# A change to a kernel

A Trainium2 kernel in raw Bass. Each change is traced through the code before it is run; then its result is given, and at the end why.

## The inputs

From the reference program:

~~~python
kernel_name = 'mk_xattn_ffn_d2_seqx_r4_824b05'
~~~

The reference program's inputs, by name, type and shape:

~~~text
x: float32 [16, 100, 256]
ctx_1024: float32 [16, 361, 256]
L0_xattn_Wq: float32 [256, 256]
L0_xattn_bq: float32 [256]
L0_xattn_Wk: float32 [256, 256]
L0_xattn_bk: float32 [256]
L0_xattn_Wv: float32 [256, 256]
L0_xattn_bv: float32 [256]
L0_xattn_Wo: float32 [256, 256]
L0_xattn_bo: float32 [256]
L0_ffn_gate_w: float32 [8, 256]
L0_ffn_expert_bias: float32 [8]
L0_ffn_w_up: float32 [8, 352, 256]
L0_ffn_w_down: float32 [8, 256, 352]
L0_ffn_shared_w_up: float32 [352, 256]
L0_ffn_shared_w_down: float32 [256, 352]
L1_xattn_W_q: float32 [256, 256]
L1_xattn_W_k: float32 [256, 256]
L1_xattn_W_v: float32 [256, 256]
L1_xattn_W_o: float32 [256, 256]
L1_ffn_weight: float32 [256, 256]
L1_ffn_bias: float32 [256]
~~~

## The kernel

This version passes the check below. Parts that the changes do not touch are left out, as marked.

~~~python
import concourse.bass as bass
from concourse import mybir
from contextlib import ExitStack
F32 = mybir.dt.float32
BF16 = mybir.dt.bfloat16
I32 = mybir.dt.int32
ALU = mybir.AluOpType
ACT = mybir.ActivationFunctionType
AX = mybir.AxisListType
BATCH, TOK, KEYS, DM = 16, 100, 361, 256
NH, HD = 16, 16
P = 128
KC = DM // P
HPC = P // HD
ROWS = NH * TOK
NT = -(-ROWS // P)
LAST_ROWS = ROWS - (NT - 1) * P
NG = -(-NT // 2)
KCH = [(c * P, min(P, KEYS - c * P)) for c in range(-(-KEYS // P))]
NKC = len(KCH)
KPAD = NKC * P
VW = HD + 1
HALF0 = HPC * TOK
SEAM = HALF0 // P
# ... lines 25 to 27 left out
HPG = 4
NGR = NH // HPG
GP = HPG * HD
GROWS = HPG * TOK
PIECES = GROWS // P
REST = GROWS - PIECES * P
HALF = 2 * PIECES
TOPK_ROUNDS = 4
NE, HID = 8, 352
HCH = [(c * P, min(P, HID - c * P)) for c in range(-(-HID // P))]
NHC = len(HCH)
HPADDED = NHC * P
PER_UP = 5
UPS = [range(x, min(x + PER_UP, NE * NHC)) for x in range(0, NE * NHC, PER_UP)]
BLK = 32
NB = DM // BLK
FP6_MAX = 7.5
ROUND_TO_GRID = 1.5 * 2.0 ** 20
GONE = -1.0e30
PICKED = 1.0e30
TICKS = 4 * NG
CG = 32
PER_Q = P // CG
SECOND = 4
NQ = NH // PER_Q
# ... lines 53 to 55 left out
    def __init__(self, off):
        self.off, self.par = off, off % 2
    def n(self, per_batch, more=0):
        return self.off * per_batch + more
class Step:
    def __init__(self, off):
        self.off = off
    def batch(self, lag):
        b = self.off - lag
        return Batch(b) if 0 <= b < BATCH else None
FIRST_STEP, LAST_STEP = -1, 18
def step_has(off, lag):
    return 0 <= off - lag < BATCH
def wait(eng, sem, value):
    if value > 0:
        eng.wait_ge(sem, value)
class Bank:
    def __init__(self, full, free, plan, first=()):
        self.full, self.free, self.plan = full, free, plan
        self.first = [(u, -1) for u in first]
    def uses(self, step):
        if callable(self.plan):
            return self.plan(step)
        return self.first if step.off == FIRST_STEP and self.first else self.plan
# ... lines 80 to 88 left out
    def wait_free(self, eng, step, use):
        wait(eng, self.free, self.before(step, use))
    def wait_full(self, eng, step, use):
        wait(eng, self.full, self.before(step, use) + 1)
    def wait_read(self, eng, step, use):
        wait(eng, self.free, self.before(step, use) + 1)
def attention_ffn_kernel(nc, a, out):
    with ExitStack() as ctx:
        def sb(name, shape, dt=F32):
            return ctx.enter_context(nc.sbuf_tensor(name, shape, dt))
        def sem(name):
            return ctx.enter_context(nc.semaphore(name))
        WNAMES = ["wq0", "wk0", "wv0", "wo0", "wq1", "wk1", "wv1", "wo1"]
        W = {n: sb(n + "_sb", [P, KC, DM]) for n in WNAMES}
# ... lines 103 to 116 left out
        X = [sb(f"Xin{q}", [TOK, DM]) for q in (0, 1)]
# ... lines 118 to 123 left out
        XN = [sb(f"XN{n}", [TOK, DM]) for n in range(4)]
        XNT = [sb(f"XNT{n}", [P, KC, TOK]) for n in range(4)]
        QT = sb("QT", [P, KC, TOK])
# ... lines 127 to 132 left out
        KP, KS = sb("KP", [P, KC, KEYS]), sb("KS", [P, KC, KEYS])
        QR = sb("QR", [P, 2, KC, TOK])
        NR = 5
        R = [sb(f"R{n}", [P, KEYS]) for n in range(NR)]
        E = [sb(f"E{n}", [P, KEYS]) for n in range(4)]
        ER = [sb(f"ER{n}", [P, KEYS]) for n in range(2)]
        WT = [sb(f"WT{n}", [P, KPAD]) for n in range(2)]
# ... lines 140 to 156 left out
        XE = sb("XE", [TOK, NE, DM], BF16)
        XET = sb("XET", [P, NE, KC, TOK], BF16)
        HR = [sb(f"HR{n}", [P, PER_UP, TOK], BF16) for n in range(3)]
        H2 = sb("H2", [P, NE * NHC, TOK], BF16)
        WQW = [x.rearrange("p c k -> p (c k)")[:, 0:KC * DM] for x in (KP[:, :, :], KS[:, :, :], K1[1][:, :, :])]
# ... lines 162 to 164 left out
        QW = [sb(f"QW{n}", [TOK, DM]) for n in range(4)]
        def pb(name):
            return ctx.enter_context(nc.psum_tensor(name, [P, 512], F32))
        S0 = [pb("S0a"), pb("S0b")]
        S1 = pb("S1")
        TB = pb("TB")
# ... lines 171 to 173 left out
        PA, PB = pb("PA"), pb("PB")
# ... lines 175 to 199 left out
        LAST_AT = 2
        def pt0_of(k):
            if k == LAST_AT:
                return (NT - 1, 1)
            return (k // 2 - 2, 0) if k % 2 and k > 3 else None
        LATER = {6: 2, 7: 4, 8: 4, 9: 4, 10: 4, 11: 4, 12: 4}
        def begins(b, t):
            if b == BATCH - 2:
                later = LATER.get(t, 0)
            else:
                later = 2 if b == BATCH - 1 else 0
            return TICKS * (b + 2) + SECOND + 2 * t + later
        TILE_AT = {begins(b, t): (t, b) for b in range(BATCH) for t in range(NT)}
        def second(st, k, behind):
            at = TILE_AT.get(TICKS * st.off + k - behind)
            return (at[0], st.off - at[1]) if at else None
        def s1_of(st, k):
            return second(st, k, 0)
        def e1_of(st, k):
            return second(st, k, 1)
        def pt1_of(st, k):
            return second(st, k, 2)
        def on_act(st, n):
            return FIRST_STEP < st.off < BATCH
        def place(n):
            return n // 3
        def alone(b):
            return b.off + 2 >= BATCH
# ... lines 228 to 242 left out
        A = Bank(sem("bank_a_full"), sem("bank_a_read"), plan_a, ("k0a", "q0", "k0b", "v0_1"))
        B = Bank(sem("bank_b_full"), sem("bank_b_read"), plan_b, ("xn0T", "v0_0", "v0_2"))
        T = Bank(sem("bank_t_full"), sem("bank_t_read"), plan_t)
        def rows_of(t):
            return LAST_ROWS if t == NT - 1 else P
        def quads_of(t):
            done = lambda u: (ROWS if u == NT - 1 else (u + 1) * P) // (PER_Q * TOK)
            return range(done(t - 1) if t else 0, done(t))
        def place_of(t):
            return 2 * (t // HALF) + t % 2, t % HALF // 2
        def tail_shift(st):
            return 4 if st.off > BATCH else 0
        def turned(C):
            return C[0:TOK, 0:NQ * P].rearrange("p (h d) -> p h d", h=NH)
        def turn(t):
            return NR - 1 if t == NT - 1 else t % (NR - 1)
        def r_of(t):
            return R[turn(t)]
        def nb0_of(t):
            return nb0[0:rows_of(t), turn(t):turn(t) + 1]
        def s1_bank(b, t):
            return S0[0] if alone(b) and alt(b, t) else S1
        def turn_bank(use, b, t):
            return S0[1] if use == "pt1" and alone(b) and alt(b, t) else TB
        def alt(b, t):
            return (b.par + t) % 2
        def ebuf(b, t):
            return (b.par + t // 2) % 2 * 2 + t % 2
        EARLY_SP = [("wk0", W["wk0"]), ("ident", ident)]
        EARLY_ACT = [("wq0", W["wq0"]), ("bk0", bk0), ("groupmask", groupmask), ("bq0", bq0)]
        N_EARLY = len(EARLY_SP) + len(EARLY_ACT)
        LATE = [("wo0", W["wo0"]), ("wq1", W["wq1"]), ("wk1", W["wk1"]), ("wv1", W["wv1"]),
                ("wo1", W["wo1"]), ("bv0", bv0), ("bo0", bo0), ("bff", bff), ("ebias", ebias), ("gate", gate_w),
                ("rope_c", rope_c), ("rope_s", rope_s), ("headmask", headmask)]
        N_LATE = len(LATE) + 3
        N_ZEROED = 1
        MOE_STAGES = 4
        CASTS = [(0, 6), (0, 14), (0, 22), (1, 6)]
        EH, EA = NE // 2, 2
        GRID = {17: range(0, 3), 18: range(3, 5), 19: range(5, 7), 21: range(7, 10)}
        FIRST_UP = 16
        DOWNS = {18: (0,), 19: (1,), 20: (2,), 21: (3, 4)}
        stage_up = PT1[:, :, :].rearrange("p c r -> p (c r)")[:, 0:KC * EH * HID].rearrange("p (c e h) -> p c e h", c=KC, e=EH)
        stage_down = PT1[:, :, :].rearrange("p c r -> p (c r)")[:, 0:EH * NHC * DM].rearrange("p (e c n) -> p e c n", e=EH, c=NHC)
        def run_steps(eng, step):
            for j in range(FIRST_STEP, LAST_STEP + 1):
                step(Step(j))
        def on_grid(eng, link, linked, marks, bufs, n, cols, ready, ops):
# ... lines 291 to 322 left out
            def load(dst, name, s):
                src = a[name]
                if dst.shape[0] == P and len(dst.shape) == 3:
                    src = src.rearrange("(c p) n -> p c n", p=P)
                sp.dma_start(dst, src).then_inc(s, 16)
            def settle():
                sp.sem_inc(sp_settled, 1)
# ... lines 330 to 392 left out
        STAGED = [KC * 16, 2 * KC * 16, 2 * KC * 16 + 2 * EH * 16, 2 * KC * 16 + 4 * EH * 16]
        @block.tensor
        def _(pe):
            def mm(o, l, r, start=True, stop=True):
                return nc.tensor.matmul(o, l, r, start=start, stop=stop)
            def settle():
                pe.sem_inc(pe_settled, 1)
            def project(rhs_of, lhs_of, o):
                for c in range(KC):
                    last = mm(o, lhs_of(c), rhs_of(c), start=(c == 0), stop=(c == KC - 1))
                return last
# ... lines 404 to 450 left out
            def turn_back(b, C, CT, ready, done):
                pe.wait_ge(ready, b.n(1, 1))
                for q in range(NQ):
                    last = nc.tensor.transpose(C[0:TOK, q * P:(q + 1) * P], CT[:, q, :], ident[:, :])
                last.then_inc(done, 1)
            def transposed(bank, ps, st, use, src, n=TOK):
                bank.wait_free(pe, st, use)
                for c in range(KC):
                    last = nc.tensor.transpose(ps[:, c * TOK:(c + 1) * TOK], src[:, c * P:(c + 1) * P], ident[0:n, 0:n])
                last.then_inc(bank.full, 1)
            def keys(bank, ps, st, use, w, m, cx):
                bank.wait_free(pe, st, use)
                return project(lambda c: cx[:, c, :], lambda c: W[w][:, c, m * P:(m + 1) * P], ps[:, 0:KEYS])
            def values(bank, ps, st, use, w, c, cx):
                bank.wait_free(pe, st, use)
                k0, kn = KCH[c]
                return project(lambda k: W[w][:, k, :], lambda k: cx[:, k, k0:k0 + kn], ps[0:kn, 0:DM])
            def transposes0(st, k):
                t, lag = pt0_of(k)
                b = st.batch(lag)
                if b:
                    pe.wait_ge(w0_ready, b.n(NT, t + 1))
                    transposes(st, ("pt0", t), b, WT[alt(b, t)], rows_of(t))
# ... lines 474 to 537 left out
            def queries0(st, prep):
                B.wait_read(pe, st, "xn0T")
                A.wait_free(pe, st, "q0")
                for m in range(KC):
                    last = project(lambda c: XNT[0][:, c, :], lambda c: W["wq0"][:, c, m * P:(m + 1) * P], PA[:, m * TOK:(m + 1) * TOK])
                last.then_inc(A.full, 1)
# ... lines 544 to 554 left out
                    values(B, PB, st, "v0_0", "wv0", 0, ctxT).then_inc(B.full, 1)
                if k == 27:
                    keys(A, PA, st, "k0b", "wk0", 1, ctxT).then_inc(A.full, 1)
                    values(B, PB, st, "v0_2", "wv0", 2, ctxT).then_inc(B.full, 1)
                    values(A, PA, st, "v0_1", "wv0", 1, ctxT).then_inc(A.full, 1)
            def work(st, k):
                prep, att0, mid, att1, tail = (st.batch(x) for x in (-1, 0, 1, 2, 3))
                if mid:
                    if k == 0:
                        if st.off == 1:
                            pe.wait_ge(late_loaded, 16 * N_LATE)
                        pe.wait_ge(ctx1_loaded, mid.n(16, 16))
                        keys(A, PA, st, "k1a", "wk1", 0, ctxT1).then_inc(A.full, 1)
                    if k == 1:
                        keys(B, PB, st, "k1b", "wk1", 1, ctxT1).then_inc(B.full, 1)
                    if k == 4:
                        turn_back(mid, C0, CT0, ct0_ready, c0_turned)
                if st.off == FIRST_STEP:
                    first_projections(st, k)
                    return
                if prep and k == 5:
                    pe.wait_ge(ctx_loaded, prep.n(16, 16))
                    values(B, PB, st, "v0_0", "wv0", 0, ctxT).then_inc(B.full, 1)
                if mid:
                    if k == 5:
                        values(A, PA, st, "v1_0", "wv1", 0, ctxT1).then_inc(A.full, 1)
                        pe.wait_ge(cx0_ready, mid.n(1, 1))
                        transposed(B, PB, st, "cx0T", CX0[:, :, :].rearrange("p h d -> p (h d)"))
                    if k == 6:
                        B.wait_read(pe, st, "cx0T")
                        B.wait_free(pe, st, "out0")
                        project(lambda c: W["wo0"][:, c, :], lambda c: CXT0[:, c, :], PB[0:TOK, 0:DM]).then_inc(B.full, 1)
                        values(A, PA, st, "v1_1", "wv1", 1, ctxT1).then_inc(A.full, 1)
                    if k == 9:
                        pe.wait_ge(xn_ready[1], mid.n(1, 1))
                        transposed(A, PA, st, "xn1T", XN[1])
                    if k == 10:
                        A.wait_read(pe, st, "xn1T")
                        B.wait_free(pe, st, "gate")
                        project(lambda c: gate_w[:, c, :], lambda c: XNT[1][:, c, :], PB[0:TOK, 0:NE]).then_inc(B.full, 1)
                        A.wait_free(pe, st, "sh_up")
                        for h in range(NHC):
                            last = project(lambda c: XNT[1][:, c, :], lambda c: sw_up[:, c, h * P:(h + 1) * P], PA[:, h * TOK:(h + 1) * TOK])
                        last.then_inc(A.full, 1)
                if prep and k == 7:
                    values(B, PB, st, "v0_2", "wv0", 2, ctxT).then_inc(B.full, 1)
                if tail:
                    d = tail_shift(st)
                    if k == 5 + d:
                        turn_back(tail, C1, CT1, ct1_ready, c1_turned)
                    if k == 7 + d:
                        pe.wait_ge(cx1_ready, tail.n(1, 1))
                        transposed(A, PA, st, "cx1T", CX1[:, :, :].rearrange("p h d -> p (h d)"))
                    if k == 8 + d:
                        A.wait_read(pe, st, "cx1T")
                        B.wait_free(pe, st, "out1")
                        project(lambda c: W["wo1"][:, c, :], lambda c: CXT1[:, c, :], PB[0:TOK, 0:DM]).then_inc(B.full, 1)
                if prep:
                    if k == 8:
                        keys(A, PA, st, "k0a", "wk0", 0, ctxT).then_inc(A.full, 1)
                    if k == 13:
                        keys(A, PA, st, "k0b", "wk0", 1, ctxT).then_inc(A.full, 1)
                    if k == 13:
                        pe.wait_ge(xn_ready[0], prep.n(1, 1))
                        transposed(B, PB, st, "xn0T", XN[0])
                    if k == 11:
                        values(A, PA, st, "v0_1", "wv0", 1, ctxT).then_inc(A.full, 1)
                    if k == 14:
                        queries0(st, prep)
                if mid:
                    if k in (15, 16):
                        half = k - 15
                        bank, ps = ((A, PA), (B, PB))[half]
                        bank.wait_free(pe, st, f"xeT{half}")
                        pe.wait_ge((xe0_ready, xe1_ready)[half], mid.n(1, 1))
                        if half == 0:
                            pe.wait_ge(xe0p_ready, mid.n(1, 1))
                        o = ps[:, :].bitcast(BF16)
                        for e in range(EH):
                            for c in range(KC):
                                n = e * KC + c
                                last = nc.tensor.transpose(o[:, n * TOK:(n + 1) * TOK], XE[:, half * EH + e, c * P:(c + 1) * P],
                                                           ident16[0:TOK, 0:TOK])
                        last.then_inc(bank.full, 1)
                    if k == 14:
                        values(B, PB, st, "v1_2", "wv1", 2, ctxT1).then_inc(B.full, 1)
                    if k == 17:
                        B.wait_free(pe, st, "moe")
                        pe.wait_ge(hs_ready, mid.n(1, 1))
                        for h, (_, hn) in enumerate(HCH):
                            mm(PB[0:TOK, 0:DM], HS2[0:hn, h, :], sw_down[0:hn, h, :], start=(h == 0), stop=False)
                    for u in DOWNS.get(k, ()):
                        expert_down(st, u)
                if mid:
                    if k == 26:
                        pe.wait_ge(xn_ready[2], mid.n(1, 1))
                        transposed(A, PA, st, "xn2T", XN[2])
                    if k == 27:
                        A.wait_read(pe, st, "xn2T")
                        A.wait_free(pe, st, "q1")
                        for m in range(KC):
                            last = project(lambda c: XNT[2][:, c, :], lambda c: W["wq1"][:, c, m * P:(m + 1) * P], PA[:, m * TOK:(m + 1) * TOK])
                        last.then_inc(A.full, 1)
                if tail:
                    if k == 24:
                        pe.wait_ge(xd_ready, tail.n(1, 1))
                        transposed(B, PB, st, "xqT", QW[3])
                    if k == 25:
                        B.wait_read(pe, st, "xqT")
                        B.wait_free(pe, st, "ff")
                        project(lambda c: w_ff_q[:, c, :], lambda c: XNT[3][:, c, :], PB[0:TOK, 0:DM]).then_inc(B.full, 1)
            def step(st):
                prep, att0, mid, att1, tail = (st.batch(x) for x in (-1, 0, 1, 2, 3))
                if st.off == 1:
                    pe.wait_ge(wff_rounded, 1)
                    for kc in range(KC):
                        for m in range(KC):
                            last = nc.tensor.transpose(S1[:, (kc * KC + m) * P:(kc * KC + m + 1) * P],
                                                       WQW[3][:, m * DM + kc * P:m * DM + (kc + 1) * P], ident[:, :])
                    last.then_inc(wff_full, 1)
                if st.off == 2:
                    pe.wait_ge(wff_ready, 1)
                for k in range(TICKS):
                    if k % 4 == 2:
                        if k // 4 == NG - 1:
                            if prep:
                                A.wait_read(pe, st, "k0a" if st.off == FIRST_STEP else "k0b")
                                scores0(prep, (0, 1))
                        elif att0:
                            t = 2 * (k // 4 + 1)
# ... lines 685 to 713 left out
        def _(act):
            def read(bank, st, use, pairs, func=ACT.Copy):
                bank.wait_full(act, st, use)
                for n, (dst, src, bias) in enumerate(pairs):
                    last = nc.scalar.activation(dst, src, func if bias is None else ACT.Identity, **({} if bias is None else {"bias": bias}))
                last.then_inc(bank.free, 1)
            def read_tokens(bank, ps, st, use, dst, bias=None):
                if bias is None:
                    read(bank, st, use, [(dst[:, :, :], ps[:, 0:KC * TOK].rearrange("p (c n) -> p c n", c=KC), None)])
                else:
                    read(bank, st, use, [(dst[:, c, :], ps[:, c * TOK:(c + 1) * TOK], bias[:, c:c + 1]) for c in range(KC)])
            def read_values(bank, ps, st, use, V, c):
                kn = KCH[c][1]
                read(bank, st, use, [(V[0:kn, c, :, 0:HD], ps[0:kn, 0:DM].rearrange("p (h d) -> p h d", h=NH), None)])
# ... lines 728 to 739 left out
            def exp_rest(b, t):
                n = rows_of(t)
                act.wait_ge(r_ready, b.n(NT, t + 1))
                wait(act, w0_ready, b.n(NT, t - 1))
                nc.scalar.activation(ER[alt(b, t)][0:n, :], r_of(t)[0:n, :], ACT.Exp, bias=nb0_of(t)).then_inc(er_ready, 1)
            def row_sum(n, b, x):
                nc.scalar.activation(XN[n][:, :], x, ACT.Copy, accum_out=rowsum[:, n:n + 1]).then_inc(sum_ready[place(n)], 1)
            def row_squares(n, b, x, count):
                act.wait_ge(mean_ready[place(n)], count)
                nc.scalar.activation(XN[n][:, :], x, ACT.Square, bias=minus_mean[:, n:n + 1], accum_out=sqsum[:, n:n + 1]).then_inc(sq_ready[place(n)], 1)
            def square(st, u):
                A.wait_read(act, st, f"up{u}")
                nc.scalar.activation(H2[:, UPS[u][0]:UPS[u][-1] + 1, :], HR[u % 3][:, 0:len(UPS[u]), :], ACT.Square).then_inc(h_ready, 1)
# ... lines 753 to 765 left out
                    read_values(B, PB, st, "v0_0", V0[prep.par], 0)
                if k == 27:
                    read(A, st, "k0b", [(K0[prep.par][:, 1, :], PA[:, 0:KEYS], bk0[:, 1:2])])
                    read_values(B, PB, st, "v0_2", V0[prep.par], 2)
                    read_values(A, PA, st, "v0_1", V0[prep.par], 1)
            def work(st, k):
                if st.off == FIRST_STEP:
                    first_projections(st, k)
                    return
                prep, att0, mid, att1, tail = (st.batch(x) for x in (-1, 0, 1, 2, 3))
                hidden = lambda x: PA[:, 0:NHC * TOK].rearrange("p (c n) -> p c n", c=NHC)
                if mid:
                    if k == 0:
                        wait(act, k1_ready, mid.n(KC))
                        read(A, st, "k1a", [(KP[:, 0, :], PA[:, 0:KEYS], None)])
                    if k == 1:
                        read(B, st, "k1b", [(KP[:, 1, :], PB[:, 0:KEYS], None)])
                    if k == 3:
                        act.wait_ge(c0_full, mid.n(1, 1))
                        nc.scalar.activation(CT0[:, :, :].rearrange("p q n -> p (q n)"), C0[:, 0:NQ * TOK], ACT.Copy).then_inc(ct0_ready, 1)
                if prep and k == 5:
                    read_values(B, PB, st, "v0_0", V0[prep.par], 0)
                if mid:
                    if k == 5:
                        read_values(A, PA, st, "v1_0", V1[mid.par], 0)
                        read_tokens(B, PB, st, "cx0T", CXT0, bv0)
                    if k == 6:
                        read_values(A, PA, st, "v1_1", V1[mid.par], 1)
                    if k == 9:
                        read_tokens(A, PA, st, "xn1T", XNT[1])
                    if k == 10:
                        wait(act, gates_ready, mid.n(1))
                        if tail:
                            act.wait_ge(cx1_ready, tail.n(1, 1))
                        B.wait_full(act, st, "gate")
                        nc.scalar.activation(gexp, PB[0:TOK, 0:NE], ACT.Exp, scale=-1.0).then_inc(B.free, 1)
                        wait(act, hs_ready, mid.n(1))
                        read(A, st, "sh_up", [(HS[:, :, :], hidden(0), None)], ACT.Relu)
                if tail and k == 4 + tail_shift(st):
                    act.wait_ge(c1_full, tail.n(1, 1))
                    nc.scalar.activation(CT1[:, :, :].rearrange("p q n -> p (q n)"), C1[:, 0:NQ * TOK], ACT.Copy).then_inc(ct1_ready, 1)
                if prep and k == 7:
                    read_values(B, PB, st, "v0_2", V0[prep.par], 2)
                if tail and k == 7 + tail_shift(st):
                    read_tokens(A, PA, st, "cx1T", CXT1)
                if tail and on_act(st, 3):
                    if k == 9:
                        B.wait_read(act, st, "out1")
                        row_sum(3, tail, X3[:, :])
                    if k == 10:
                        row_squares(3, tail, X3[:, :], tail.n(1, 1))
                if prep and on_act(st, 0):
                    if k == 9:
                        act.wait_ge(x_loaded, prep.n(16, 16))
                        row_sum(0, prep, X[prep.par][:, :])
                    if k == 11:
                        row_squares(0, prep, X[prep.par][:, :], prep.n(1))
                if prep:
                    if k == 8:
                        read(A, st, "k0a", [(K0[prep.par][:, 0, :], PA[:, 0:KEYS], bk0[:, 0:1])])
                    if k == 13:
                        read(A, st, "k0b", [(K0[prep.par][:, 1, :], PA[:, 0:KEYS], bk0[:, 1:2])])
                    if k == 13:
                        read_tokens(B, PB, st, "xn0T", XNT[0])
                    if k == 11:
                        read_values(A, PA, st, "v0_1", V0[prep.par], 1)
                    if k == 14:
                        wait(act, qb0_ready, prep.n(KC))
                        read_tokens(A, PA, st, "q0", QT, bq0)
                if mid:
                    if k == FIRST_UP:
                        hidden_units(st, 0)
                    if k in (15, 16):
                        half = k - 15
                        bank, ps = ((A, PA), (B, PB))[half]
                        read(bank, st, f"xeT{half}", [(XET[:, half * EH:(half + 1) * EH, :, :].rearrange("p e c n -> p (e c n)"),
                                                     ps[:, :].bitcast(BF16)[:, 0:EH * KC * TOK], None)])
                    if k == 14:
                        read_values(B, PB, st, "v1_2", V1[mid.par], 2)
                    if k == 13:
                        act.wait_ge(gates_ready, mid.n(1, 1))
                        for e in range(EA):
                            last = nc.scalar.activation(XE[:, e, :], XN[1][:, :], ACT.Copy, scale=gates[:, e:e + 1])
                        last.then_inc(xe0_ready, 1)
                    if FIRST_UP <= k < FIRST_UP + len(UPS) - 1:
                        hidden_units(st, k - FIRST_UP + 1)
                    if k == FIRST_UP + 3:
                        square(st, len(UPS) - 2)
                    if k == FIRST_UP + 4:
                        square(st, len(UPS) - 1)
                if mid:
                    if k == 26:
                        read_tokens(A, PA, st, "xn2T", XNT[2])
                    if k == 27:
                        wait(act, qb1_ready, mid.n(KC))
                        read(A, st, "q1", [(QR[:, 0, :, :].rearrange("p c n -> p (c n)"), PA[:, 0:KC * TOK], None)])
                if tail and k == 24:
                    read_tokens(B, PB, st, "xqT", XNT[3])
                if (st.off, k) in CASTS:
                    part = CASTS.index((st.off, k))
                    act.wait_ge(moe_staged, STAGED[part])
                    es = slice((part % 2) * EH, (part % 2) * EH + EH)
                    if part < 2:
                        for c in range(KC):
                            last = nc.scalar.activation(w_up[:, c, es, 0:HID], stage_up[:, c], ACT.Copy)
                    else:
                        nc.scalar.activation(w_down[:, es, 0:2, :], stage_down[:, :, 0:2, :], ACT.Copy)
                        last = nc.scalar.activation(w_down[0:HCH[2][1], es, 2, :], stage_down[0:HCH[2][1], :, 2, :], ACT.Copy)
                    last.then_inc(moe_cast, 1)
                if st.off == 1 and k == 1:
                    act.wait_ge(wff_full, 1)
                    nc.scalar.activation(w_ff_q[:, :, :], S1[:, 0:KC * DM].rearrange("p (c n) -> p c n", c=KC), ACT.Copy).then_inc(wff_ready, 1)
            def exp_all(b, t):
                n, q = rows_of(t), alt(b, t)
                act.wait_ge(nb0_ready, b.n(NT, t + 1))
                act.wait_ge(s0_read, b.n(NT, t + 1))
                wait(act, w0_ready, b.n(NT, t - 2 if t < 3 else t - 3))
                nc.scalar.activation(E[ebuf(b, t)][0:n, :], S0[q][0:n, 0:KEYS], ACT.Exp, bias=nb0_of(t)).then_inc(e0_ready, 1)
            def step(st):
                prep, att0, mid, att1, tail = (st.batch(x) for x in (-1, 0, 1, 2, 3))
                if st.off == 1:
                    act.wait_ge(late_loaded, 16 * N_LATE)
                for k in range(TICKS):
                    if k == 0 and mid:
                        exp_rest(mid, NT - 1)
                    if k >= 4 and k % 4 < 2 and att0:
                        exp_rest(att0, 2 * (k // 4 - 1) + k % 4)
                    if k % 4 == 1 and att0:
                        for t in range(k // 4 * 2, min(k // 4 * 2 + 2, NT)):
# ... lines 895 to 897 left out
                        read_weights(st, ("pt0", pt0_of(k)[0]), st.batch(pt0_of(k)[1]), PT0, pt0_of(k)[0])
                    if pt1_of(st, k) and st.batch(pt1_of(st, k)[1]):
                        read_weights(st, ("pt1", pt1_of(st, k)[0], st.off - pt1_of(st, k)[1]), st.batch(pt1_of(st, k)[1]), PT1, pt1_of(st, k)[0])
                    if e1_of(st, k) and st.batch(e1_of(st, k)[1]):
                        t, b = e1_of(st, k)[0], st.batch(e1_of(st, k)[1])
                        n, q = rows_of(t), alt(b, t)
                        act.wait_ge(nb1_ready, b.n(NT, t + 1))
                        nc.scalar.activation(E1[q][0:n, 0:KEYS], s1_bank(b, t)[0:n, 0:KEYS], ACT.Exp, bias=nb1[0:n, t:t + 1]).then_inc(e1_ready, 1)
            for name, dst in EARLY_ACT:
                src = a[name]
                if name == "wq0":
                    src = src.rearrange("(c p) n -> p c n", p=P)
                act.dma_start(dst[:], src).then_inc(early_loaded, 16)
            act.wait_ge(c_cleared, 1)
            nc.scalar.activation(rec0[0:1, 0:1], C0[0:1, 0:1], ACT.Exp)
            act.wait_ge(zeroed, N_ZEROED)
            act.wait_ge(early_loaded, 16 * N_EARLY)
            run_steps(act, step)
        @block.vector
        def _(dve):
            chain = [0]
            def link(ins):
                chain[0] += 1
                ins.then_inc(dve_chain, 1)
                return chain[0]
            def linked(n):
                dve.wait_ge(dve_chain, n)
            def settle():
                dve.sem_inc(dve_settled, 1)
            marks = {}
            def layer_stats(x, n):
                marks["s", n] = link(nc.vector.bn_stats(stats[:, n, :], x))
            def layer_mv(n):
                linked(marks["s", n])
                nc.vector.bn_aggr(mv[:, n, :], stats[:, n, :]).then_inc(mv_ready[n], 1)
            def reciprocals(b, C, rec, ready, key):
                dve.wait_ge(ready, b.n(1, 1))
                marks[key] = link(nc.vector.reciprocal(rec[:, :], turned(C)[:, :, HD]))
            def normalise(C, CX, rec, ready, key):
                linked(marks[key])
                nc.vector.tensor_tensor(CX[:, :, :], turned(C)[:, :, 0:HD],
                                        rec[:, :].unsqueeze(2).to_broadcast([TOK, NH, HD]), ALU.mult).then_inc(ready, 1)
            def side(st, h):
                prep, att0, mid, att1, tail = (st.batch(x) for x in (-1, 0, 1, 2, 3))
                if tail:
                    d = 2 * tail_shift(st)
                    if h == 12 + d:
                        reciprocals(tail, C1, rec1, c1_turned, "r1")
                    if h == 13 + d:
                        normalise(C1, CX1, rec1, cx1_ready, "r1")
                    if h == 17 + d:
                        B.wait_full(dve, st, "out1")
                        nc.vector.tensor_tensor(X3[:, :], PB[0:TOK, 0:DM], X2[tail.par][:, :], ALU.add).then_inc(B.free, 1)
                    if h == 18 + d:
                        B.wait_read(dve, st, "out1")
                        if not on_act(st, 3):
                            layer_stats(X3[:, :], 3)
                    if h == 19 + d and not on_act(st, 3):
                        layer_mv(3)
                    if h == 20 + d and st.off == LAST_STEP:
                        dve.wait_ge(rstd_ready, 1)
                        nc.vector.tensor_scalar(XN[3][:, :], X3[:, :], mv[:, 3, 0:1], rstd[:, 3:4], ALU.subtract, ALU.mult).then_inc(xn_ready[3], 1)
                    if h == 25 + d:
                        dve.wait_ge(xn_ready[3], tail.n(1, 1))
                        marks["q"] = link(nc.vector.tensor_reduce(qs[0:TOK, 0, 0:NB], XN[3][:, :].rearrange("p (b k) -> p b k", k=BLK),
                                                                  AX.X, ALU.max, apply_absolute_value=True))
                    if h == 26 + d:
                        linked(marks["q"])
                        marks["q"] = link(nc.vector.tensor_scalar(qs[0:TOK, 1, 0:NB], qs[0:TOK, 0, 0:NB], 1.0 / FP6_MAX, 1e-30, ALU.mult, ALU.max))
                    if h == 27 + d:
                        linked(marks["q"])
                        nc.vector.reciprocal(qs[0:TOK, 2, 0:NB], qs[0:TOK, 1, 0:NB]).then_inc(scale_ready, 1)
                    if h == 35 and st.off == LAST_STEP:
                        dve.wait_ge(scale_ready, tail.n(1, 1))
                        inv = qs[0:TOK, 2, 0:NB].unsqueeze(2).to_broadcast([TOK, NB, BLK])
                        nc.vector.tensor_tensor(QW[0][:, :].rearrange("p (b k) -> p b k", k=BLK), XN[3][:, :].rearrange("p (b k) -> p b k", k=BLK),
                                                inv, ALU.mult).then_inc(y_ready, 1)
                    if h == 32 + d // 2:
                        dve.wait_ge(y_ready, tail.n(1, 1))
                        marks["q"] = link(nc.vector.tensor_scalar(QW[1][:, :].bitcast(I32), QW[0][:, :].bitcast(I32),
                                                                  0x7F800000, None, ALU.bitwise_and))
                    if h == 34 + d // 2:
                        linked(marks["q"])
                        nc.vector.tensor_scalar(QW[1][:, :], QW[1][:, :], 1.0, None, ALU.max).then_inc(binade_ready, 1)
                    if 40 <= h < 47 and not att0:
                        if h == 40:
                            dve.wait_ge(binade_ready, tail.n(1, 1))
                        joined_grid(h - 40)
                    if h == 54:
                        B.wait_full(dve, st, "ff")
                        dve.wait_ge(x3b_ready, tail.n(1, 1))
                        dve.wait_ge(stored, tail.n(16, 16))
                        nc.vector.tensor_tensor(X4[tail.par][:, :], PB[0:TOK, 0:DM], X3[:, :], ALU.add).then_inc(B.free, 1)
                    if h == 55:
                        B.wait_read(dve, st, "ff")
                        dve.sem_inc(x4_ready, 1)
                if mid:
                    if h == 9:
                        reciprocals(mid, C0, rec0, c0_turned, "r0")
                    if h == 10:
                        normalise(C0, CX0, rec0, cx0_ready, "r0")
                    if h == 13:
                        B.wait_full(dve, st, "out0")
                        dve.wait_ge(xb_ready, mid.n(1, 1))
                        nc.vector.tensor_tensor(X1[:, :], PB[0:TOK, 0:DM], X[mid.par][:, :], ALU.add).then_inc(B.free, 1)
                    if h == 14:
                        B.wait_read(dve, st, "out0")
                        dve.sem_inc(x1_ready, 1)
                        layer_stats(X1[:, :], 1)
                    if h == 15:
                        layer_mv(1)
                    if h == 44:
                        B.wait_full(dve, st, "moe")
                        nc.vector.tensor_tensor(X2[mid.par][:, :], PB[0:TOK, 0:DM], X1[:, :], ALU.add).then_inc(B.free, 1)
                    if h == 45:
                        B.wait_read(dve, st, "moe")
                        layer_stats(X2[mid.par][:, :], 2)
                    if h == 46:
                        layer_mv(2)
                if prep and not on_act(st, 0):
                    if h == 16:
                        dve.wait_ge(x_loaded, prep.n(16, 16))
                        layer_stats(X[prep.par][:, :], 0)
                    if h == 17:
                        layer_mv(0)
                at = e1_of(st, h // 2) if h % 2 else None
                b1 = st.batch(at[1]) if at else None
                if b1:
                    t, n = at[0], rows_of(at[0])
                    dve.wait_ge(s1_full, b1.n(NT, t + 1))
                    nc.vector.tensor_reduce(nb1[0:n, t:t + 1], s1_bank(b1, t)[0:n, 0:KEYS], AX.X, ALU.max, negate=True).then_inc(nb1_ready, 1)
                if st.off == 0:
# ... lines 1030 to 1156 left out
        def _(gp):
            chain, marks = [0], {}
            def link(ins):
                chain[0] += 1
                ins.then_inc(gp_chain, 1)
                return chain[0]
            def linked(n):
                gp.wait_ge(gp_chain, n)
            def settle():
                gp.sem_inc(gp_settled, 1)
            def mean_of(n, count):
                gp.wait_ge(sum_ready[place(n)], count)
                nc.gpsimd.tensor_scalar(minus_mean[:, n:n + 1], rowsum[:, n:n + 1], -1.0 / DM, 1.0, ALU.mult, ALU.mult).then_inc(mean_ready[place(n)], 1)
            def norm_of(x, n, count):
                gp.wait_ge(mean_ready[place(n)], count)
                gp.wait_ge(sq_ready[place(n)], count)
                m = link(nc.gpsimd.tensor_scalar(rstd[:, n:n + 1], sqsum[:, n:n + 1], 1.0 / DM, 1e-5, ALU.mult, ALU.add))
                linked(m)
                m = link(nc.gpsimd.tensor_tensor(rstd[:, n:n + 1], rstd[:, n:n + 1], minus_half[0:TOK, :], ALU.pow))
                linked(m)
                nc.gpsimd.tensor_scalar(XN[n][:, :], x, minus_mean[:, n:n + 1], rstd[:, n:n + 1], ALU.add, ALU.mult).then_inc(xn_ready[n], 1)
            def layer_norm(b, x, n, free=None):
                gp.wait_ge(mv_ready[n], b.n(1, 1) if n in (1, 2) else max(b.off - BATCH + 4, 1))
                settle()
                m = link(nc.gpsimd.tensor_scalar(rstd[:, n:n + 1], mv[:, n, 1:2], 1e-5, None, ALU.add))
                linked(m)
                m = link(nc.gpsimd.tensor_tensor(rstd[:, n:n + 1], rstd[:, n:n + 1], minus_half[0:TOK, :], ALU.pow))
                linked(m)
                if free:
                    wait(gp, free[0], free[1])
                nc.gpsimd.tensor_scalar(XN[n][:, :], x, mv[:, n, 0:1], rstd[:, n:n + 1], ALU.subtract, ALU.mult).then_inc(xn_ready[n], 1)
            def by_head(QB, h, q, ready):
                c0 = H1_PAD if h else 0
                nc.gpsimd.tensor_tensor(QB[h][:, c0:c0 + HPC * TOK].rearrange("p (h n) -> p h n", h=HPC), q.unsqueeze(1).to_broadcast([P, HPC, TOK]),
                                        headmask[:, :].unsqueeze(2).to_broadcast([P, HPC, TOK]), ALU.mult).then_inc(ready, 1)
            def by_group(c, q):
                return nc.gpsimd.tensor_tensor(QB0[:, c, :].rearrange("p (h n) -> p h n", h=HPG), q.unsqueeze(1).to_broadcast([P, HPG, TOK]),
                                               groupmask[:, 0:HPG].unsqueeze(2).to_broadcast([P, HPG, TOK]), ALU.mult)
            def rest_rows(c, q):
                m0 = HPG + c * NGR
                return nc.gpsimd.tensor_tensor(QL0[:, c, :].rearrange("p (g r) -> p g r", g=NGR),
                                               q[:, TOK - REST:TOK].unsqueeze(1).to_broadcast([P, NGR, REST]),
                                               groupmask[:, m0:m0 + NGR].unsqueeze(2).to_broadcast([P, NGR, REST]), ALU.mult)
            def scaled(dst, n, cols, src, ready):
                inv = qs[0:n, 2, 0:cols // BLK].unsqueeze(2).to_broadcast([n, cols // BLK, BLK])
                nc.gpsimd.tensor_tensor(dst[:, :].rearrange("p (b k) -> p b k", k=BLK), src.rearrange("p (b k) -> p b k", k=BLK),
                                        inv, ALU.mult).then_inc(ready, 1)
# ... lines 1204 to 1209 left out
            def step(st):
                prep, att0, mid, att1, tail = (st.batch(x) for x in (-1, 0, 1, 2, 3))
                for k in range(TICKS):
# ... lines 1213 to 1218 left out
                    if k % 4 == 0 and att0:
                        for t in range(k // 4 * 2, min(k // 4 * 2 + 2, NT)):
                            n, q = rows_of(t), alt(att0, t)
                            gp.wait_ge(v1_ready, att0.n(NT, t + 1))
                            wait(gp, er_ready, att0.n(NT, t - 3))
                            settle()
                            nc.gpsimd.tensor_scalar(nb0_of(t), V8[0:n, q, 0, 0:1], -1.0, 1.0, ALU.mult, ALU.mult).then_inc(nb0_ready, 1)
                    if k == 0 and mid:
                        difference(mid, NT - 1, Step(st.off - 1))
                    if k >= 4 and k % 4 < 2 and att0:
                        t = 2 * (k // 4 - 1) + k % 4
                        if t == 0 and mid:
                            T.wait_full(gp, Step(st.off - 1), ("pt0", NT - 2))
                        if t == 1 and mid:
                            T.wait_full(gp, st, ("pt0", NT - 1))
                        difference(att0, t, st)
                    if mid:
                        if k == 6:
                            gp.wait_ge(k1_swapped, mid.n(32, 32))
                            link(nc.gpsimd.tensor_tensor(KP[:, :, :], KP[:, :, :], rope_c[:, :].unsqueeze(1).to_broadcast([P, KC, KEYS]), ALU.mult))
                        if k == 11:
                            A.wait_read(gp, st, "sh_up")
                            nc.gpsimd.tensor_tensor(HS2[:, :, :], HS[:, :, :], HS[:, :, :], ALU.mult).then_inc(hs_ready, 1)
                        if k == 11:
                            marks["k"] = link(nc.gpsimd.tensor_tensor(KS[:, :, :], KS[:, :, :], rope_s[:, :].unsqueeze(1).to_broadcast([P, KC, KEYS]), ALU.mult))
                        if k == 13:
                            gp.wait_ge(gates_ready, mid.n(1, 1))
                            settle()
                            for half, experts in ((0, range(EA, EH)), (1, range(EH, NE))):
                                for e in experts:
                                    last = nc.gpsimd.tensor_scalar(XE[:, e, :], XN[1][:, :], gates[:, e:e + 1], 1.0, ALU.mult, ALU.mult)
                                last.then_inc((xe0p_ready, xe1_ready)[half], 1)
                        if k == 25:
                            wait(gp, s1_full, mid.n(NT, -NT))
                            linked(marks["k"])
                            for h in range(KC):
                                nc.gpsimd.tensor_tensor(K1[mid.par][:, h, :], KP[:, h, :], KS[:, h, :], ALU.add).then_inc(k1_ready, 1)
                        if k == 24:
                            layer_norm(mid, X2[mid.par][:, :], 2)
                    if att1:
                        if k == 1:
                            gp.wait_ge(q1_swapped, att1.n(32, 32))
                            c = rope_c[:, 0:TOK].unsqueeze(1).to_broadcast([P, KC, TOK])
                            s = rope_s[:, 0:TOK].unsqueeze(1).to_broadcast([P, KC, TOK])
                            link(nc.gpsimd.tensor_tensor(QR[:, 0], QR[:, 0], c, ALU.mult))
                            linked(link(nc.gpsimd.tensor_tensor(QR[:, 1], QR[:, 1], s, ALU.mult)))
                            marks["q"] = link(nc.gpsimd.tensor_tensor(QR[:, 0], QR[:, 0], QR[:, 1], ALU.add))
                        if k in (2, 3):
                            h = k - 2
                            wait(gp, s1_full, att1.n(NT, 0 if h else SEAM + 1 - NT))
                            linked(marks["q"])
                            by_head(QB1, h, QR[:, 0, h, :], qb1_ready)
                    if tail:
                        d = tail_shift(st)
                        if k == 10 + d and st.off == LAST_STEP:
                            gp.wait_ge(mv_ready[3], tail.off - BATCH + 4)
                            linked(link(nc.gpsimd.tensor_scalar(rstd[:, 3:4], mv[:, 3, 1:2], 1e-5, None, ALU.add)))
                            nc.gpsimd.tensor_tensor(rstd[:, 3:4], rstd[:, 3:4], minus_half[0:TOK, :], ALU.pow).then_inc(rstd_ready, 1)
                        if on_act(st, 3) and k == 11:
                            norm_of(X3[:, :], 3, tail.n(1, 1))
                        if k == 10 + d and st.off != LAST_STEP and not on_act(st, 3):
                            layer_norm(tail, X3[:, :], 3)
                        if k == 14 + d and st.off != LAST_STEP:
                            gp.wait_ge(scale_ready, tail.n(1, 1))
                            scaled(QW[0], TOK, DM, XN[3][:, :], y_ready)
                        if k == 15 + d:
                            gp.wait_ge(xn_ready[3], tail.n(1, 1))
                            nc.gpsimd.tensor_tensor(X3[:, :], X3[:, :], bff[:, :], ALU.add).then_inc(x3b_ready, 1)
                        if k == 17 and att0:
                            gp.wait_ge(binade_ready, tail.n(1, 1))
                            settle()
                        if k in GRID and att0:
                            on_grid(nc.gpsimd, link, linked, marks, QW, TOK, DM, xd_ready, GRID[k])
                    if prep:
                        if on_act(st, 0) and k == 12:
                            norm_of(X[prep.par][:, :], 0, prep.n(1))
                        if k == 9 and not on_act(st, 0):
                            layer_norm(prep, X[prep.par][:, :], 0)
                        if st.off == FIRST_STEP and k == 14:
                            gp.wait_ge(early_loaded, 16 * N_EARLY)
                            nc.gpsimd.tensor_copy(ident16[:, :], ident[:, :])
                        if k in (15, 23):
                            h = (k - 15) // 8
                            A.wait_read(gp, st, "q0")
                            if att0:
                                gp.wait_ge(s0_full, att0.n(NT, (HALF, NT)[h]))
                            if h:
                                for c in range(KC):
                                    rest_rows(c, QT[:, c, :])
                            by_group(h, QT[:, h, :]).then_inc(qb0_ready, 1)
                    if att0 and k == 15:
                        if st.off == 0:
                            gp.wait_ge(late_loaded, 16 * N_LATE)
                        gp.wait_ge(xn_ready[0], att0.n(1, 1))
                        nc.gpsimd.tensor_tensor(X[att0.par][:, :], X[att0.par][:, :], bo0[:, :], ALU.add).then_inc(xb_ready, 1)
                    if st.off == 0:
                        if k == 2:
                            gp.wait_ge(wff_scaled, 1)
                            scaled(WQW[0], P, KC * DM, WQW[0][:, :], wff_y)
                        if k == 5:
                            gp.wait_ge(wff_binade, 1)
                        if 5 <= k < 15:
                            on_grid(nc.gpsimd, link, linked, marks, WQW, P, KC * DM, wff_rounded, [k - 5])
                if chain[0]:
                    linked(chain[0])
                    gp.sem_clear(gp_chain)
                chain[0] = 0
            ms = [(w_up[:, c, :, HID:HPADDED], 0.0) for c in range(KC)]
            ms += [(sw_up[:, :, HID:HPADDED], 0.0), (minus_half[:, :], -0.5), (gbias[:, :], GONE), (gkeys[:, :], GONE)]
            for q in (0, 1):
                ms += [(WT[q][:, KEYS:KPAD], 0.0), (E1[q][:, KEYS:KPAD], 0.0), (V0[q][:, :, :, HD], 1.0), (V1[q][:, :, :, HD], 1.0)]
            ms += [(QB1[0][:, HALF0:H0_COLS], 0.0), (QB1[1][:, 0:H1_PAD], 0.0)]
            for dst, value in ms:
                last = nc.gpsimd.memset(dst, value)
            last.then_inc(zeroed, 1)
            gp.wait_ge(zeroed, 1)
            run_steps(gp, step)
def _rope_tables():
    import numpy as np
    f = np.arange(0, HD, 2, dtype=np.float32) / np.float32(HD)
    inv = (np.float32(1.0) / np.power(np.float32(10000.0), f)).astype(np.float32)
    angle = np.outer(np.arange(KEYS, dtype=np.float32), inv).astype(np.float32)
    d = np.arange(P) % HD
    c = np.cos(angle).astype(np.float32).T[d // 2]
    s = np.sin(angle).astype(np.float32).T[d // 2] * np.where(d % 2 == 0, -1.0, 1.0).astype(np.float32)[:, None]
    return np.ascontiguousarray(c), np.ascontiguousarray(s.astype(np.float32))
def _masks():
    import numpy as np
    p = np.arange(P)
    own = p[:, None] // HD % HPG == np.arange(HPG)[None]
    last = p[:, None] // HD % HPG == PIECES
    rest = [last & (np.arange(NGR)[None] == 2 * c + p[:, None] // GP) for c in range(KC)]
    return np.where(np.concatenate([own] + rest, axis=1), np.float32(HD ** -0.5), np.float32(0.0)).astype(np.float32)
def kernel(**inputs):
    import numpy as np
    import concourse.bacc as bacc
    from concourse.bass_utils import run_bass_kernel_spmd
    g = {k: np.asarray(v) for k, v in inputs.items()}
    cols = lambda v: v.reshape(KC, P).T
    order = [h * HD + d for quad in QUADS0 for h in quad for d in range(HD)]
    rope_c, rope_s = _rope_tables()
    data = {
        "x": g["x"], "ctxT": g["ctx_1024"].transpose(0, 2, 1),
        "wq0": g["L0_xattn_Wq"].T, "wk0": g["L0_xattn_Wk"].T, "wv0": g["L0_xattn_Wv"].T, "wo0": g["L0_xattn_Wo"].T[order],
        "bq0": cols(g["L0_xattn_bq"]), "bk0": cols(g["L0_xattn_bk"]), "bv0": cols(g["L0_xattn_bv"][order]), "bo0": np.broadcast_to(g["L0_xattn_bo"][None], (TOK, DM)),
# ... lines 1364 to 1375 left out
    aps = {k: nc.dram_tensor(f"in_{k}", v.shape, mybir.dt.from_np(v.dtype), kind="ExternalInput").ap() for k, v in data.items()}
    out = nc.dram_tensor("out", (BATCH, TOK, DM), F32, kind="ExternalOutput").ap()
# ... lines 1378 to 1381 left out
~~~

## The check

Each version is built for the chip and then run in the instruction-level simulator with its race detector on. The run must end, and the outputs must be finite and agree with the reference within bounds. A version can fail by a data race, a semaphore race, a deadlock, NaN or inf, wrong values, a read of memory that it has not written, or a refusal by the build. The simulator fills memory that was never written with NaN and refuses most reads of bytes that still belong to an earlier tile.

## Change 1, to the kernel above

~~~diff
--- before.py
+++ after.py
@@ -614,12 +614,12 @@
                         keys(A, PA, st, "k0a", "wk0", 0, ctxT).then_inc(A.full, 1)
                     if k == 13:
                         keys(A, PA, st, "k0b", "wk0", 1, ctxT).then_inc(A.full, 1)
-                    if k == 13:
+                    if k == 14:
                         pe.wait_ge(xn_ready[0], prep.n(1, 1))
                         transposed(B, PB, st, "xn0T", XN[0])
                     if k == 11:
                         values(A, PA, st, "v0_1", "wv0", 1, ctxT).then_inc(A.full, 1)
-                    if k == 14:
+                    if k == 15:
                         queries0(st, prep)
                 if mid:
                     if k in (15, 16):
@@ -825,11 +825,11 @@
                         read(A, st, "k0a", [(K0[prep.par][:, 0, :], PA[:, 0:KEYS], bk0[:, 0:1])])
                     if k == 13:
                         read(A, st, "k0b", [(K0[prep.par][:, 1, :], PA[:, 0:KEYS], bk0[:, 1:2])])
-                    if k == 13:
+                    if k == 14:
                         read_tokens(B, PB, st, "xn0T", XNT[0])
                     if k == 11:
                         read_values(A, PA, st, "v0_1", V0[prep.par], 1)
-                    if k == 14:
+                    if k == 15:
                         wait(act, qb0_ready, prep.n(KC))
                         read_tokens(A, PA, st, "q0", QT, bq0)
                 if mid:
@@ -957,14 +957,14 @@
                     if h == 20 + d and st.off == LAST_STEP:
                         dve.wait_ge(rstd_ready, 1)
                         nc.vector.tensor_scalar(XN[3][:, :], X3[:, :], mv[:, 3, 0:1], rstd[:, 3:4], ALU.subtract, ALU.mult).then_inc(xn_ready[3], 1)
-                    if h == 25 + d:
+                    if h == 25 + (d or 2):
                         dve.wait_ge(xn_ready[3], tail.n(1, 1))
                         marks["q"] = link(nc.vector.tensor_reduce(qs[0:TOK, 0, 0:NB], XN[3][:, :].rearrange("p (b k) -> p b k", k=BLK),
                                                                   AX.X, ALU.max, apply_absolute_value=True))
-                    if h == 26 + d:
+                    if h == 26 + (d or 2):
                         linked(marks["q"])
                         marks["q"] = link(nc.vector.tensor_scalar(qs[0:TOK, 1, 0:NB], qs[0:TOK, 0, 0:NB], 1.0 / FP6_MAX, 1e-30, ALU.mult, ALU.max))
-                    if h == 27 + d:
+                    if h == 27 + (d or 2):
                         linked(marks["q"])
                         nc.vector.reciprocal(qs[0:TOK, 2, 0:NB], qs[0:TOK, 1, 0:NB]).then_inc(scale_ready, 1)
                     if h == 35 and st.off == LAST_STEP:
@@ -1278,7 +1278,7 @@
                             norm_of(X3[:, :], 3, tail.n(1, 1))
                         if k == 10 + d and st.off != LAST_STEP and not on_act(st, 3):
                             layer_norm(tail, X3[:, :], 3)
-                        if k == 14 + d and st.off != LAST_STEP:
+                        if k == 14 + (d or 1) and st.off != LAST_STEP:
                             gp.wait_ge(scale_ready, tail.n(1, 1))
                             scaled(QW[0], TOK, DM, XN[3][:, :], y_ready)
                         if k == 15 + d:
@@ -1297,8 +1297,8 @@
                         if st.off == FIRST_STEP and k == 14:
                             gp.wait_ge(early_loaded, 16 * N_EARLY)
                             nc.gpsimd.tensor_copy(ident16[:, :], ident[:, :])
-                        if k in (15, 23):
-                            h = (k - 15) // 8
+                        if k in (16, 23):
+                            h = (k - 16) // 7
                             A.wait_read(gp, st, "q0")
                             if att0:
                                 gp.wait_ge(s0_full, att0.n(NT, (HALF, NT)[h]))
~~~

### Trace

1. The hunks, in diff order.
 - PE `work`: the `xn0T` transposes (XN[0] to PB, bank B) move from tick 13 to 14. `queries0` (PA, bank A use `q0`) moves from 14 to 15.
 - ACT `work`: the `xn0T` read into XNT[0] moves from 13 to 14. The `q0` read into QT moves from 14 to 15.
 - DVE `side`: three scale operations on `qs` move from h = 25, 26, 27 to 27, 28, 29 when d = 0. They touch XN[3], `dve_chain` and `scale_ready`.
 - GpSimd: `scaled(QW[0], ...)` moves from k = 14 to 15 when d = 0 and increments `y_ready`.
 - GpSimd: the `by_group` pair moves from k = 15, 23 to 16, 23, with index `(k - 16) // 7`. It touches QT, QB0, QL0 and `qb0_ready`.

2. Constants. ROWS = 1600, so NT = 13, LAST_ROWS = 64, NG = 7 and TICKS = 28. GROWS = 400, PIECES = 3 and HALF = 6. LAST_STEP is 18. No shape or buffer grows.

3. Does bank B still see its uses in plan order? `before(step, use)` counts positions in a plan whose body, `plan_b`, is left out, so the relative order has to be preserved. Old PE order around there was `xn0T` at 13, `v1_2` at 14, `xeT1` at 16. Both of the first two now fall in tick 14. Inside `work`, the `if prep:` block holding `if k == 14: ... transposed(B, PB, st, "xn0T", XN[0])` precedes the `if mid:` block holding `values(B, PB, st, "v1_2", ...)`. The issue order stays `xn0T`, `v1_2`, `xeT1`.
 On ACT, `read_tokens(B, PB, st, "xn0T", XNT[0])` is likewise in the prep block, above the mid block with `read_values(B, PB, st, "v1_2", ...)`. The two sequences agree with each other and with the old one, so the counts are unchanged.

4. Bank A. Old PE order: `k0a` 8, `sh_up` 10, `v0_1` 11, `k0b` 13, `q0` 14, `xeT0` 15. Now `q0` shares tick 15 with `xeT0`. `if k == 15: queries0(st, prep)` ends the prep block, and `if k in (15, 16):` opens the following mid block, giving `q0` then `xeT0`. ACT at tick 15 runs `read_tokens(A, PA, st, "q0", QT, bq0)` in prep before `read(bank, st, "xeT0", ...)` in mid. No swap occurs. Step 0 has prep and no mid, so neither tie exists there. A middle step such as 8 has both. Step 15 has mid but `batch(-1)` is 16, hence no prep. Steps 17 and 18, where shifted `out1` lands at k = 12, have no prep either.

5. Can the tie make a cycle? PE tick 14 waits `xn_ready[0]` for prep, incremented by GpSimd `norm_of` at k = 12. PE then issues `v1_2`, whose `wait_free` needs the `xn0T` read; ACT performs that in its tick 14 before touching `v1_2`. PE tick 15: `B.wait_read(pe, st, "xn0T")` is met by that same ACT read, then `q0` is filled. ACT tick 15 first waits `qb0_ready >= prep.n(2)`. For step 8, prep is batch 9, so the value is 18, from batches 0 to 8, whose last increment was at k = 23 of step 7. For step -1 this branch is not reached. PE `xeT0` then needs the `q0` read, which ACT issues next. The chain has no return edge.

6. Do the data orders survive? XNT[0] is rewritten by ACT in tick 14 after the previous step's `queries0` read it; ACT's earlier `A.wait_full` for `q0` of that step came from the last matmul's own increment. PE matmuls complete in program order, as the Trainium skill's TensorE page states, so that increment covers both projections. XN[0] is overwritten by ACT `row_sum` at k = 9 of the next step, after ACT's `B.wait_full` for this `xn0T`. QT is guarded by `qb0_ready`. All three guards move with their operations.

7. `by_group` index. k = 16 gives 0 // 7 = 0 and k = 23 gives 7 // 7 = 1, so `h` is 0 and 1 as before. `s0_full` is awaited at `att0.n(NT, 6)` and then `att0.n(NT, 13)`; PE issues tiles 4 and 5 at tick 6 by `t = 2 * (k // 4 + 1)` and tile 12 at tick 22, though the loop tail is left out. The `A.wait_read(gp, st, "q0")` at GpSimd tick 16 follows ACT's tick 15 read. Tick 16 also has the `nb0` and `difference` work earlier in the body; their DVE and ACT producers belong to tiles 6, 8 and 9, and none visible waits on `qb0_ready` of the next batch. The first needed consumer of half 0 is `scores0(prep, (0, 1))` at tick 26; its body is left out.

8. First step. GpSimd now reaches `by_group` at k = 16 instead of 15, and `first_projections` supplies `q0`. Its printed tail at k = 27 uses `k0b`, `v0_2` and `v0_1`; `k0b` and `v0_1` come after `q0` in the tuple `("k0a", "q0", "k0b", "v0_1")`. `k0a` must be read before tick 26's scores. A one-tick shift in GpSimd, with nothing of its own between that others await, adds no edge.

9. The scale chain. For d = 0, `d or 2` gives h = 27, 28, 29. Each operation still awaits the previous `marks["q"]`, and the next use of that mark is h = 32, which awaits `y_ready`. GpSimd's `scaled` at k = 15 awaits `scale_ready`, produced at h = 29, inside DVE tick 14. DVE's h = 32 is tick 16, after GpSimd tick 15. For steps 17 and 18, DVE d = 8 gives 33, 34, 35 and GpSimd d = 4 gives 18, all unchanged. At step 18, h = 35 runs the reciprocal above its `wait_ge(scale_ready, ...)`, as before. DVE code at h = 27 to 29 beyond the printed part of `side` is left out; in the printed part, with d = 0, only `nb1` reductions fall there.

10. Does `scaled` at k = 15 collide with `X3 += bff`, also k = 15? It reads XN[3] and `qs` and writes QW[0], while the add touches X3 and `bff`. The operands are disjoint. QW[0] had its DVE readers covered by the GpSimd wait on `binade_ready` at k = 17 of the previous step. The wait at k = 17 this step needs DVE h = 34, which needs `y_ready` from k = 15: forward only. The next rewrite of XN[3] by ACT follows `B.wait_read` of `out1`, a DVE operation issued after DVE had awaited this step's `y_ready`, so the later read stays covered.

11. Weighing. No fault surfaced in the printed lines. The riskiest new placement is bank B in tick 14, where `xn0T` and `v1_2` now meet; source order, prep block above mid block on both PE and ACT, keeps the count of uses right. What remains is hidden DVE and score code that might wait across the moved ticks. The forecast is a clean run.

Verdict before the run: it passes the check (chance of passing: 90 in 100).

### Result

The version passed the check.

## Why change 1 passed

A near version deadlocked:

~~~text
DeadlockException: Deadlock detected!
simulate(): machine quiescent with 31 timeline(s) still parked — deadlock:
  core 0 I-13243: parked on SemWait { wait: SyncWait { sync_type: semaphore, id: 132, ant_name: Some("nb1_ready"), wait_mode: sem_ge_imm, wait_value: Some(202), wait_reg: None }, receive_overhead_ns: 8 }
  core 0 I-18978: parked on SemWait { wait: SyncWait { sync_type: semaphore, id: 173, ant_name: Some("y_ready"), wait_mode: sem_ge_imm, wait_value: Some(15), wait_reg: None }, receive_overhead_ns: 7 }
[cut]
~~~

From that version to this one:

~~~diff
--- before.py
+++ after.py
@@ -958,12 +958,12 @@
                         dve.wait_ge(rstd_ready, 1)
                         nc.vector.tensor_scalar(XN[3][:, :], X3[:, :], mv[:, 3, 0:1], rstd[:, 3:4], ALU.subtract, ALU.mult).then_inc(xn_ready[3], 1)
-                    if h == 27 + d:
+                    if h == 25 + (d or 2):
                         dve.wait_ge(xn_ready[3], tail.n(1, 1))
                         marks["q"] = link(nc.vector.tensor_reduce(qs[0:TOK, 0, 0:NB], XN[3][:, :].rearrange("p (b k) -> p b k", k=BLK),
                                                                   AX.X, ALU.max, apply_absolute_value=True))
-                    if h == 28 + d:
+                    if h == 26 + (d or 2):
                         linked(marks["q"])
                         marks["q"] = link(nc.vector.tensor_scalar(qs[0:TOK, 1, 0:NB], qs[0:TOK, 0, 0:NB], 1.0 / FP6_MAX, 1e-30, ALU.mult, ALU.max))
-                    if h == 29 + d:
+                    if h == 27 + (d or 2):
                         linked(marks["q"])
                         nc.vector.reciprocal(qs[0:TOK, 2, 0:NB], qs[0:TOK, 1, 0:NB]).then_inc(scale_ready, 1)
@@ -1279,5 +1279,5 @@
                         if k == 10 + d and st.off != LAST_STEP and not on_act(st, 3):
                             layer_norm(tail, X3[:, :], 3)
-                        if k == 15 + d and st.off != LAST_STEP:
+                        if k == 14 + (d or 1) and st.off != LAST_STEP:
                             gp.wait_ge(scale_ready, tail.n(1, 1))
                             scaled(QW[0], TOK, DM, XN[3][:, :], y_ready)
~~~

The close place is the scale chain in the last steps. A step with `st.off > BATCH` has `tail_shift` 4, so DVE `side` has d = 8. There `h == 32 + d // 2` is h = 36 and waits for `y_ready`. At step 17 GpSimd raises `y_ready` in `scaled`, after `gp.wait_ge(scale_ready, ...)`, and `scale_ready` comes from the DVE reciprocal. That reciprocal must therefore precede h = 36 on the DVE queue. `h == 27 + (d or 2)` puts it at h = 35. With d = 0 it is at 29, before 32.

The near version used `29 + d`, which gives 37. The message fits: `y_ready` at 15 is `tail.n(1, 1)` for batch 14, hence step 17, where DVE would park at h = 36 before its own reciprocal. `nb1_ready` at 202 is 13 * 15 + 7, batch 15 tile 6. Its DVE reduction belongs to h = 39, behind the parked wait. With d = 0 both versions use 27, 28, 29, so only the shifted steps differ.

The rule comes from the code: a producer queued behind a wait that depends on it never issues. Step 18 of the near version (h = 35 waiting for `scale_ready`) would fail likewise; not run.

The moved `xn0T` and `q0` uses keep bank order, since the prep block precedes the mid block on PE and ACT. `plan_a` and `plan_b` are left out.

On a chip. No chip run of this version is shown, and a pass in the simulator leaves that open.

The trace in hindsight. The forecast was right. Step 9 decided it with "33, 34, 35", but called this "unchanged" and compared the `y_ready` wait only at h = 32; the shifted wait is h = 36, one slot after the reciprocal. Step 11 ranked bank B riskiest, while the narrow margin was here.

Step 4, "`k0a` 8, `sh_up` 10", is incomplete: `xn1T` uses bank A at 9. Step 9, "Each operation still awaits the previous `marks["q"]`", is false for the first of the three: the `tensor_reduce` awaits only `xn_ready[3]`.

Step 10, "`binade_ready` at k = 17 of the previous step", is false for step 17: step 16 has no `att0`, so that wait is absent, and step 17's `scale_ready` wait is the later gate. Its "next rewrite of XN[3] by ACT" is also false from step 16, where `on_act` is false.

Steps 3, 4, 7, 8 and 9 rest partly on left-out plans, scores and `side` lines; the pass settles those doubts for the simulator.

To carry over. When operations in a tick schedule move by a phase-dependent offset, compute every phase's slot and compare it with each wait on the same queue that depends on their result, especially where that wait shifts by a different amount, such as `d // 2` against `d`.
